# Perceiver block with routed experts: building the additive mask on the Vector engine instead of GpSimd, and the block's closing GpSimd drain

A Trainium2 kernel in raw Bass, reviewed for correctness before it was run.

## The reference

~~~python
import numpy as np
import jax
import jax.numpy as jnp
def _softmax(x, axis=-1):
    return jax.nn.softmax(x, axis=axis)
def _gelu(x):
    return jax.nn.gelu(x, approximate=True)
def _silu(x):
    return jax.nn.silu(x)
def _sigmoid(x):
    return jax.nn.sigmoid(x)
def _layernorm(x, axis=-1, eps=1e-05):
    m = jnp.mean(x, axis=axis, keepdims=True)
    v = jnp.var(x, axis=axis, keepdims=True)
    return (x - m) / jnp.sqrt(v + eps)
def _scatter_add(tgt, idx, src, axis=0):
    return tgt.at[idx].add(src)
def _segment_sum(src, seg, n):
    return jax.ops.segment_sum(src, seg, n)
kernel_name = 'mk_perceiver_d1_seqx_r2_258c3a'
def setup_inputs(seed: int=0):
    np.random.seed(seed)
    _w = jnp.asarray
    def _rec_inputs():
        import jax
        import jax.numpy as jnp
        _rk = jax.random.key(seed)
        x = 7.22e-05 + 1 * jax.random.normal(jax.random.fold_in(_rk, 1), (16, 64, 512), jnp.float32)
        _lenS = 64 - jax.random.randint(jax.random.fold_in(_rk, 7), (16,), 0, max(1, 64 // 4) + 1, jnp.int32)
        _lenS2 = 1601 - jax.random.randint(jax.random.fold_in(_rk, 8), (16,), 0, max(1, 1601 // 4) + 1, jnp.int32)
        _ctx_1024P = jax.random.normal(jax.random.fold_in(_rk, 11), (16, 16, 512), jnp.float32)
        _ctx_1024c = jax.random.dirichlet(jax.random.fold_in(_rk, 511), 0.3 * jnp.ones((16,), jnp.float32), (16, 1601))
        _ctx_1024t = jnp.einsum('bsk,bkd->bsd', _ctx_1024c, _ctx_1024P)
        _ctx_1024t = _ctx_1024t * jax.lax.rsqrt(jnp.mean(jnp.square(_ctx_1024t)) + 1e-12) * 0.953939
        ctx_1024 = 4.13588e-05 + 0.999923 * (_ctx_1024t + 0.3 * jax.random.normal(jax.random.fold_in(_rk, 611), (16, 1601, 512), jnp.float32))
        _validS = jnp.arange(64)[None, :] < _lenS[:, None]
        _validS2 = jnp.arange(1601)[None, :] < _lenS2[:, None]
        _causal = jnp.tril(jnp.ones((64, 64), dtype=bool))
        mask_BxSxS2_ik1 = jnp.where(jnp.broadcast_to(_validS2[:, None, :], (16, 64, 1601)), 1, 0).astype(jnp.int32)
        return (x, ctx_1024, mask_BxSxS2_ik1)
    x, ctx_1024, mask_BxSxS2_ik1 = _rec_inputs()
    def _L0_xattn_setup():
        import jax, jax.numpy as jnp
        import numpy as np
        NEG = -9000000000000000.0
        EPS = 1e-05
        key = jax.random.key(seed)
        k1, k2, k3, k4 = jax.random.split(key, 4)
        B, S, D = (4, 1024, 512)
        q = jax.random.normal(k1, (B, S, D), dtype=jnp.float32)
        k = jax.random.normal(k2, (B, S, D), dtype=jnp.float32)
        v = jax.random.normal(k3, (B, S, D), dtype=jnp.float32)
        mask = jax.random.randint(k4, (B, S, S), 0, 2, dtype=jnp.int32)
        gamma = jnp.ones((D,), dtype=jnp.float32)
        beta = jnp.zeros((D,), dtype=jnp.float32)
        return {'q': q, 'k': k, 'v': v, 'mask': mask, 'gamma': gamma, 'beta': beta}
    _L0_xattn_all = _L0_xattn_setup()
    _L0_xattn_in = {k: v for k, v in _L0_xattn_all.items() if k in ('gamma', 'beta')}
    del _L0_xattn_all
    def _L0_attn_setup():
        import jax, jax.numpy as jnp
        import numpy as np
        B, S, H = (8, 1024, 512)
        key = jax.random.key(seed)
        k1, k2, k3 = jax.random.split(key, 3)
        x = jax.random.normal(k1, (B, S, H), dtype=jnp.float32)
        W_qkv = jax.random.normal(k2, (3 * H, H), dtype=jnp.float32) / np.sqrt(H)
        W_out = jax.random.normal(k3, (H, H), dtype=jnp.float32) / np.sqrt(H)
        return {'x': x, 'W_qkv': W_qkv, 'W_out': W_out}
    _L0_attn_all = _L0_attn_setup()
    _L0_attn_in = {k: v for k, v in _L0_attn_all.items() if k in ('W_qkv', 'W_out')}
    del _L0_attn_all
    def _L0_ffn_setup():
        import jax, jax.numpy as jnp
        import numpy as np
        HIDDEN = 512
        NUM_EXPERTS = 8
        TOP_K = 2
        FFN = 2048
        BATCH, SEQ = (4, 1024)
        key = jax.random.key(seed)
        k_x, k_r, k_w1, k_w2 = jax.random.split(key, 4)
        x = jax.random.normal(k_x, (BATCH, SEQ, HIDDEN), dtype=jnp.float32)
        router_w = jax.random.normal(k_r, (NUM_EXPERTS, HIDDEN), dtype=jnp.float32) * (1.0 / np.sqrt(HIDDEN))
        lim = float(np.sqrt(6.0 / (FFN + HIDDEN)))
        expert_w1 = jax.random.uniform(k_w1, (NUM_EXPERTS, FFN, HIDDEN), dtype=jnp.float32, minval=-lim, maxval=lim)
        expert_w2 = jax.random.uniform(k_w2, (NUM_EXPERTS, HIDDEN, FFN), dtype=jnp.float32, minval=-lim, maxval=lim)
        return {'x': x, 'router_w': router_w, 'expert_w1': expert_w1, 'expert_w2': expert_w2}
    _L0_ffn_all = _L0_ffn_setup()
    _L0_ffn_in = {k: v for k, v in _L0_ffn_all.items() if k in ('router_w', 'expert_w1', 'expert_w2')}
    del _L0_ffn_all
    return {'x': x, 'ctx_1024': ctx_1024, 'mask_BxSxS2_ik1': mask_BxSxS2_ik1, 'L0_xattn_gamma': _L0_xattn_in['gamma'], 'L0_xattn_beta': _L0_xattn_in['beta'], 'L0_attn_W_qkv': _L0_attn_in['W_qkv'], 'L0_attn_W_out': _L0_attn_in['W_out'], 'L0_ffn_router_w': _L0_ffn_in['router_w'], 'L0_ffn_expert_w1': _L0_ffn_in['expert_w1'], 'L0_ffn_expert_w2': _L0_ffn_in['expert_w2']}
def reference(x, ctx_1024, mask_BxSxS2_ik1, L0_xattn_gamma, L0_xattn_beta, L0_attn_W_qkv, L0_attn_W_out, L0_ffn_router_w, L0_ffn_expert_w1, L0_ffn_expert_w2):
    import jax
    import jax.numpy as jnp
    def _L0_xattn_ref(q, k, v, mask, gamma, beta):
        import jax, jax.numpy as jnp
        import numpy as np
        NEG = -9000000000000000.0
        EPS = 1e-05
        d_k = q.shape[-1]
        logits = jnp.einsum('bsd,btd->bst', q, k) / jnp.sqrt(jnp.asarray(d_k, q.dtype))
        logits = jnp.where(mask == 0, jnp.asarray(NEG, logits.dtype), logits)
        attn = jax.nn.softmax(logits, axis=-1)
        x = jnp.einsum('bst,btd->bsd', attn, v)
        mu = jnp.mean(x, axis=-1, keepdims=True)
        var = jnp.mean(jnp.square(x - mu), axis=-1, keepdims=True)
        xhat = (x - mu) * jax.lax.rsqrt(var + EPS)
        return xhat * gamma + beta
    def _L0_attn_ref(x, W_qkv, W_out):
        import jax, jax.numpy as jnp
        import numpy as np
        B, S, H = (8, 1024, 512)
        h = x.shape[-1]
        scale = 1.0 / np.sqrt(h).astype(np.float32)
        y = jnp.einsum('bsh,oh->bso', x, W_qkv).reshape(*x.shape, 3)
        q, k, v = (y[..., 0], y[..., 1], y[..., 2])
        scores = jnp.einsum('bqh,bkh->bqk', q, k) * scale
        attn = jax.nn.softmax(scores, axis=-1)
        ctx = jnp.einsum('bqk,bkh->bqh', attn, v)
        out = jnp.einsum('bsh,oh->bso', ctx, W_out)
        return out
    def _L0_ffn_ref(x, router_w, expert_w1, expert_w2):
        import jax, jax.numpy as jnp
        import numpy as np
        HIDDEN = 512
        NUM_EXPERTS = 8
        TOP_K = 2
        FFN = 2048
        BATCH, SEQ = (4, 1024)
        B, S, D = x.shape
        xf = x.reshape(-1, D)
        scores = xf @ router_w.T
        top_v, top_i = jax.lax.top_k(scores, TOP_K)
        routing_w = jax.nn.softmax(top_v, axis=-1)
        out = jnp.zeros_like(xf)
        for e in range(NUM_EXPERTS):
            w_e = jnp.sum(jnp.where(top_i == e, routing_w, 0.0), axis=-1)
            h = jax.nn.gelu(xf @ expert_w1[e].T, approximate=False)
            out = out + h @ expert_w2[e].T * w_e[:, None]
        return out.reshape(B, S, D)
    x = x + _L0_xattn_ref(_layernorm(x, axis=-1), ctx_1024, ctx_1024, mask_BxSxS2_ik1, L0_xattn_gamma, L0_xattn_beta)
    x = x + _L0_attn_ref(_layernorm(x, axis=-1), L0_attn_W_qkv, L0_attn_W_out)
    x = x + _L0_ffn_ref(_layernorm(x, axis=-1), L0_ffn_router_w, L0_ffn_expert_w1, L0_ffn_expert_w2)
    return x
_drawn_inputs = setup_inputs
def setup_inputs(seed=0):
    import zlib
    import numpy as np
    out = dict(_drawn_inputs(seed))
    spreads = {'L0_xattn_gamma': (1.0, 0.2), 'L0_xattn_beta': (0.0, 0.1)}
    factors = {}
    for name, (base, spread) in spreads.items():
        noise = np.random.default_rng([zlib.crc32(name.encode()), seed]).standard_normal(out[name].shape)
        drawn = base * np.exp(spread * noise) if base else spread * noise
        out[name] = jnp.asarray(drawn.astype(out[name].dtype))
    for name, factor in factors.items():
        out[name] = (out[name] * factor).astype(out[name].dtype)
    return out
~~~

## The kernel before

This version passed the check below.

Parts that the change does not touch are left out, as marked.

~~~python
from contextlib import ExitStack
import concourse.bass as bass
from concourse import mybir
ALU = mybir.AluOpType
ACT = mybir.ActivationFunctionType
AX = mybir.AxisListType
F32 = mybir.dt.float32
F32R = mybir.dt.float32r
I32 = mybir.dt.int32
P = 128
BATCH, SEQ, D = 16, 64, 512
T = 1601
TILES = BATCH * SEQ // P
KC = D // P
BLK = 512
CHUNKS = -(-T // P)
T_REST = T - (CHUNKS - 1) * P
NBLK = -(-T // BLK)
EXPERTS, FFN = 8, 2048
FB = FFN // BLK
FC = FFN // P
WB, WBLK = 2 * FB, KC * BLK
TOP_K = 2
TOKENS = TILES * P
SLOTS = (TOP_K * TOKENS + EXPERTS * (P - 1)) // P
ROOM = TOKENS // P + 1
PLACES = EXPERTS * ROOM
ROW = 16
WIDTHS = (288, 320, 288, 272, 256, 248, 240, 240)
MORE = 15
WIDEST = max(WIDTHS)
KINDS = WIDTHS + (P,)
LAG = 2
RING = 4
COUNT_AT = (5, 9, 13)
UP_BANKS = 3
TURN = 7
SCALE = float(D) ** -0.5
EPS = 1e-5
MASKED = -9000000000000000.0
LIMIT = 2.0 ** 53
HUGE = 3.0e38
GUESS = float(0x5F3759DF - 2 ** 31)
ROOT_SCALE = (1024.0 / 27.0) ** 2
C_ID, C_TRI, C_ONE, C_ME, C_SPARE, C_EXP = 0, P, 2 * P, 3 * P, 3 * P + 1, 3 * P + 2
C_ROOM = C_EXP + EXPERTS
C_SLOT = C_ROOM + EXPERTS
C_END = C_SLOT + SLOTS * EXPERTS
LOADED_TURNED = 3
PV_ORDER = [NBLK - 1] + list(range(NBLK - 1))
BANKS = 4
RESTS = 2
LAST = TILES - 1
def fill_order():
# ... lines 55 to 59 left out
    for n in range(KC):
        yield "wv", 0, n
    yield "qr", 0, 0
    for kind in ("xq", "rest0", "rest1"):
        yield kind, 1, 0
    for n in range(KC):
        yield "vo", 0, n
    for r in range(1, TILES):
        for n in range(NBLK):
            yield "p", r - 1, n
        for kind, t in (("logit", r - 3), ("xn", r - 2), ("qr", r), ("rank", r - 3), ("g", r - 2), ("s", r - 2),
                        ("u", r - 2), ("pt", r - 2), ("out", r - 2), ("xq", r + 1), ("rest0", r + 1),
                        ("rest1", r + 1), ("xr", r - 2)):
# ... lines 73 to 81 left out
FILLS = list(fill_order())
FILL = {key: i for i, key in enumerate(FILLS)}
def by_act(kind, t, n):
    if kind == "pt":
        return t == LAST - 1
    return n % 2 == 0 if kind in ("wq", "wk", "m") else kind not in ("vo", "out", "qr", "logit", "rank")
ACTS = [by_act(kind, t, n) for kind, t, n in FILLS]
def filled_at(kind, t, n=0):
# ... lines 90 to 119 left out
PER_CHUNK = [FC] * len(KINDS)
PER_BLOCK = [WB] * len(KINDS)
PER_WINDOW = [1] * len(KINDS)
PER_TILE = [len(tiles_in(width)) for width in KINDS]
PER_X = [KC] + PER_TILE[1:]
PER_THIRD = [[int(len(tiles_in(width)) > t) for width in KINDS] for t in range(3)]
PER_TURNED = [2 * int(width > 2 * P) for width in KINDS]
PER_TURNED_TILE = [len(tiles_in(width)) * int(width > 2 * P) for width in KINDS]
# ... lines 128 to 136 left out
STATIC = [Window(kind) for kind in range(EXPERTS)]
# ... lines 138 to 149 left out
STATIC_ADDS = [(sum(PER_TILE[:EXPERTS]) + 1 - half) // 2 for half in range(2)]
# ... lines 151 to 155 left out
def build(nc, x, ctx_in, ctx_turned, mask, gamma, beta, w_qkv, w_out, w_router, w1, w2, consts, acc):
    tokens_x = nc.dram_tensor("tokens_x", (TOKENS + P, D), F32, kind="Internal").ap()
    slots_m = nc.dram_tensor("slots_m", (PLACES * P, ROW), F32, kind="Internal").ap()
    with ExitStack() as stack:
        def sb(name, shape, dt=F32):
            return stack.enter_context(nc.sbuf_tensor(name, shape, dt))
        def sem(name):
            return stack.enter_context(nc.semaphore(name))
# ... lines 164 to 170 left out
        with nc.sbuf_tensor("arena", [P, 45704], F32) as arena:
            pass
        with (nc.sbuf_tensor("before_raw", [P, 13312], F32), nc.sbuf_tensor("w_raw_a", [P, 6, WBLK], F32) as w_raw_a,
              nc.sbuf_tensor("w_raw_b", [P, 2, WBLK], F32) as w_raw_b):
            pass
        with (nc.sbuf_tensor("before_values", [P, 2048], F32), nc.sbuf_tensor("values_high", [P, KC, D], F32R) as values_high):
            pass
        with (nc.sbuf_tensor("before_low0", [P, 7680], F32), nc.sbuf_tensor("values_low0", [P, D], F32R) as values_low0):
            pass
        with (nc.sbuf_tensor("before_low1", [P, 40576], F32), nc.sbuf_tensor("values_low1", [P, D], F32R) as values_low1):
            pass
        with (nc.sbuf_tensor("before_low2", [P, 44680], F32), nc.sbuf_tensor("values_low2", [P, 2, D], F32R) as values_low2):
# ... lines 183 to 225 left out
        rw_sb = own_space[:, 2 * P:].rearrange("p (k e) -> p k e", k=KC)
        mask_sb = arena[:, 8192:8192 + T].bitcast(I32)
        bound = arena[:, 9793:9793 + T]
        prob = arena[:, 11394:11394 + T]
        prob_by_row = prob[:, 0:T - T_REST].rearrange("q (b p c) -> q b c p", p=P, c=BLK // P)
# ... lines 231 to 293 left out
        ps = stack.enter_context(nc.psum_tensor("ps", [P, 8 * BLK], F32))
# ... lines 295 to 297 left out
        x_later_in = [sem(f"x_later_in{i}") for i in range(2)]
        id_in, cst_in, gb_in = sem("id_in"), sem("cst_in"), sem("gb_in")
        wq_in, wk_in = [[sem(f"{name}_in{k}") for k in range(KC)] for name in ("wq", "wk")]
        vo_high, xn_high, xn_split = sem("vo_high"), sem("xn_high"), sem("xn_split")
# ... lines 302 to 305 left out
        rest_here = [sem(f"rest_here{i}") for i in range(RESTS)]
        mask_in = sem("mask_in")
        v_own, p_own = sem("v_own"), sem("p_own")
        xq_ready = sem("xq_ready")
        filled = sem("filled")
        copied = {True: sem("copied_by_act"), False: sem("copied_by_dve")}
        scored = sem("scored")
        bound_ready = sem("bound_ready")
        masked = sem("masked")
        negtop_ready = sem("negtop_ready")
        exp_done = sem("exp_done")
        pv_block = sem("pv_block")
        att_read = sem("att_read")
        res1 = sem("res1")
        row_counted = sem("row_counted")
        table_set, zero_out, zeros_set, spare_out = sem("table_set"), sem("zero_out"), sem("zeros_set"), sem("spare_out")
        biased = sem("biased")
        pr_clear = sem("pr_clear")
        xn_ready = sem("xn_ready")
        top_ready = sem("top_ready")
        xn2_ready = sem("xn2_ready")
        picked, ratio_set, ratio_ready = sem("picked"), sem("ratio_set"), sem("ratio_ready")
        gates_ready = sem("gates_ready")
        pos_ready = sem("pos_ready")
        sent, acc_set = sem("sent"), sem("acc_set")
        count_done = sem("count_done")
        places_free = sem("places_free")
        x_out = [sem(f"x_out{i}") for i in range(2)]
        order_ready, more_ready = sem("order_ready"), sem("more_ready")
        row_steps = sem("row_steps")
        m_here = sem("m_here")
        places_listed, early_here, hot_ready = sem("places_listed"), sem("early_here"), sem("hot_ready")
        x_here = [sem(f"x_here{t}") for t in range(3)]
        raw_here = [sem(f"raw_here{j}") for j in range(WB)]
        w_high_ready, w_ready = sem("w_high_ready"), sem("w_ready")
        x_turned, x_high_ready, x_ready = sem("x_turned"), sem("x_high_ready"), sem("x_ready")
        up_done, gelu_done = sem("up_done"), sem("gelu_done")
        h_high_ready, h_ready = sem("h_high_ready"), sem("h_ready")
        down_done, first_tile_done = sem("down_done"), sem("first_tile_done")
        yT_by_act, yT_by_dve = sem("yT_by_act"), sem("yT_by_dve")
        y_turned, y_ready = sem("y_turned"), sem("y_ready")
        added = [sem(f"added{half}") for half in range(2)]
        block = stack.enter_context(nc.Block())
        def in_use(eng):
            return eng.value_load(used[0:1, :], min_val=0, max_val=MORE)
        def load_block(eng, e, j):
            w, n = (w2, j // 2) if j % 2 else (w1, j // 2)
            eng.dma_start(w_raw[j], w[bass.ds(e, 1), :, n * WBLK:(n + 1) * WBLK].rearrange("o p n -> p (o n)")
                          ).then_inc(raw_here[j], 16)
        def wait_past(eng, semaphore, value):
            if not isinstance(value, int) or value > 0:
                eng.wait_ge(semaphore, value)
        def tile_of(j):
            return res[:, j * D:(j + 1) * D]
        def runs(j):
            return 0 <= j < TILES
        def carry_waits(dve):
            dve.memset(small[:, 20:21], 0.0)
        def carry_pool_waits(pool, own, column=22):
            if not isinstance(own.before, int) or own.before + own.n >= 1:
                pool.wait_ge(own.semaphore, own.before + own.n)
            pool.tensor_tensor(small[:, column:column + 1], small[:, 21:22], small[:, 21:22], ALU.add
                               ).then_inc(own.semaphore, 1)
            own.n += 1
        def wait_copied(eng, kind, t, n=0):
            act, count = copied_at(kind, t, n)
            eng.wait_ge(copied[act], count)
        @block.sync
        def _(sp):
            def load_ctx(p, blk):
                if p == LAST:
                    sp.wait_ge(scored, scored_at(LAST, blk))
                elif p >= 1:
                    sp.wait_ge(pv_block, summed_at(p - 1, blk))
# ... lines 380 to 393 left out
            def load_mask(p):
                if p >= 1:
                    sp.wait_ge(bound_ready, p)
                sp.dma_start(mask_sb, mask[p * P:(p + 1) * P, :]).then_inc(mask_in, 16)
            def store_sum(t):
                act, count = copied_at("out", t)
# ... lines 400 to 427 left out
            for r in range(1, TILES):
                if runs(r + 1):
                    for blk in range(NBLK - 1):
                        load_turned(r + 1, blk)
                if runs(r + 2):
                    sp.dma_start(tile_of(r + 2), x[(r + 2) * P:(r + 3) * P, :]).then_inc(x_later_in[r % 2], 16)
                for blk in range(NBLK - 1):
                    load_ctx(r, blk)
                    if blk == 0 and runs(r + 2):
                        load_mask(r + 2)
                if r == LAST:
                    for blk in range(NBLK - 1):
                        sp.wait_ge(pv_block, summed_at(LAST - 1, blk))
                        load_block(sp, 0, 2 * blk)
                        load_block(sp, 0, 2 * blk + 1)
                if runs(r - 2):
                    store_token(r - 2)
            sp.wait_ge(pv_block, summed_at(LAST, 0))
# ... lines 446 to 452 left out
                store_sum(t)
            sp.wait_ge(spare_out, 4 * 16)
            for t in (LAST - 1, LAST):
                store_token(t)
                store_sum(t)
            sp.wait_ge(acc_set, 16 * TILES)
            for par in range(2):
                sp.wait_ge(x_out[par], 16 * (TILES // 2))
            sp.wait_ge(order_ready, 1)
            for w in STATIC[1:]:
                e = sp.value_load(order_i[0:1, w.kind:w.kind + 1], min_val=0, max_val=EXPERTS - 1)
                before = STATIC[w.kind - 1]
                for f in range(FB):
                    sp.wait_ge(up_done, before.at(PER_CHUNK, 4 * f + 4))
                    load_block(sp, e, 2 * f)
                    sp.wait_ge(down_done, before.at(PER_CHUNK, 4 * f + 4))
                    load_block(sp, e, 2 * f + 1)
            sp.wait_ge(more_ready, 1)
            more = in_use(sp)
            with sp.If(more > 0):
                with sp.Fori(0, MORE) as i:
                    with sp.If(more > i):
                        w = Window(EXPERTS, i)
                        e = sp.value_load(more_e[0:1, bass.ds(i, 1)], min_val=0, max_val=EXPERTS - 1)
                        sp.wait_ge(up_done, w.at(PER_CHUNK))
                        sp.wait_ge(down_done, w.at(PER_CHUNK))
                        for j in range(WB):
                            load_block(sp, e, j)
        @block.gpsimd
        def _(pool):
            own = Steps(pool, p_own)
            def bounds(p):
                pool.wait_ge(mask_in, p * 16 + 16)
                if p >= 1:
                    wait_copied(pool, "qr", p - 1)
                carry_pool_waits(pool, own)
                pool.tensor_scalar(bound, mask_sb, 0, MASKED - LIMIT, ALU.is_equal, ALU.mult).then_inc(bound_ready, 1)
            def add_bias(j):
                pool.wait_ge(xq_ready, j + 1)
                carry_pool_waits(pool, own)
                pool.tensor_tensor(tile_of(j), tile_of(j), bet, ALU.add).then_inc(biased, 1)
            def places_kept(t):
                pool.wait_ge(sent, t * (16 * TOP_K))
                if t < LAST:
                    pool.tensor_tensor(small[:, 40 + t:41 + t], small[:, 21:22], small[:, 21:22], ALU.add
                                       ).then_inc(places_free, 1)
            def send(t):
                par = t % 2
                if 1 <= t < LAST:
                    places_kept(t)
                pool.wait_ge(gates_ready, t + 1)
                pool.wait_ge(pos_ready, t + 1)
                carry_pool_waits(pool, own)
                for n in range(TOP_K):
                    where = bass.IndirectOffsetOnAxis(ap=pos[par][:, n:n + 1], axis=0)
                    pool.indirect_dma_start(out=slots_m, out_offset=where, in_=meta[par][:, n, :], in_offset=None
                                            ).then_inc(sent, 16)
            pool.iota(row_no, pattern=[[1, PLACES]], base=0, channel_multiplier=PLACES).then_inc(row_counted, 1)
            own.then_next(pool.memset(small[:, 21:22], 0.0))
            for n in range(2):
                pool.memset(small[:, 24 + n:25 + n], 0.0).then_inc(places_free, 1)
            bounds(0)
            pool.wait_ge(gb_in, 32)
            add_bias(0)
            bounds(1)
            pool.wait_ge(zero_out, 16)
            for r in range(1, TILES):
                add_bias(r)
                if runs(r + 1):
                    bounds(r + 1)
                if runs(r - 3):
                    send(r - 3)
            rows = Steps(pool, row_steps)
            def table(w, row, ring, here):
                n = len(w.tiles)
                pool.dma_start(ahead[ring][:, 0:n, :], slots_m[bass.ds(row, n * P), :].rearrange("(t p) d -> p t d", p=P)
                               ).then_inc(here, 16)
            def gather(w, ring):
                for t, (a, m) in enumerate(w.tiles):
                    carry_pool_waits(pool, rows, 27)
                    pool.indirect_dma_start(
                        out=xg[t][0:m, :], out_offset=None, in_=tokens_x,
                        in_offset=bass.IndirectOffsetOnAxis(ap=ahead[ring][:, t, :].bitcast(I32)[0:m, 1:2], axis=0)
                    ).then_inc(x_here[t], 16)
            def fetch(w, row):
                table(w, row, w.ring, m_here)
                pool.wait_ge(x_turned, w.at(PER_X))
                pool.wait_ge(m_here, w.at(PER_WINDOW, 1) * 16)
                gather(w, w.ring)
            pool.wait_ge(pv_block, summed_at(LAST, PV_ORDER[0]))
            pool.memset(zeros, 0.0).then_inc(zeros_set, 1)
            send(LAST - 2)
            pool.iota(place_no_i, pattern=[[1, WIDTHS[0]]], base=1, channel_multiplier=0).then_inc(places_listed, 1)
            pool.wait_ge(sent, (LAST - 1) * 16 * TOP_K)
            table(STATIC[0], 0, 3, early_here)
            pool.wait_ge(pv_block, NBLK * TILES)
            for par in range(2):
                pool.wait_ge(x_out[par], 16 * (TILES // 2 - 1))
            pool.wait_ge(spare_out, 4 * 16)
            pool.wait_ge(early_here, 16)
            gather(STATIC[0], 3)
# ... lines 554 to 556 left out
            def add(w):
                for half in range(2):
                    wait_past(pool, added[half], adds_before(w, half) * 16)
                for t, (a, m) in enumerate(w.tiles):
                    pool.wait_ge(y_ready, w.at(PER_TILE, t + 1))
                    carry_pool_waits(pool, own)
                    pool.indirect_dma_start(
                        out=acc, out_offset=bass.IndirectOffsetOnAxis(ap=ahead[w.ring][:, t, :].bitcast(I32)[0:m, 1:2],
# ... lines 565 to 591 left out
            for half in range(2):
                pool.wait_ge(added[half], STATIC_ADDS[half] * 16)
        @block.tensor
        def _(pe):
            att_ps = bank(NBLK - 1)
# ... lines 597 to 650 left out
            def rest_scores(p):
                wait_copied(pe, "rest1", p)
                o = open_fill("qr", p)
                for k in range(KC):
                    for b in range(2):
# ... lines 656 to 721 left out
            def weigh(t):
                wait_copied(pe, "pt", t)
                wait_copied(pe, "u", t)
                o = open_fill("out", t)
                pe.matmul(o, prT, uu, start=True, stop=True).then_inc(filled, 1)
            def turn_second(t):
                pe.wait_ge(xn2_ready, t + 1)
# ... lines 729 to 737 left out
            def ranks(t):
                par = t % 2
                pe.wait_ge(picked, t + 1)
                o = open_fill("rank", t)[:, 0:EXPERTS]
                pe.matmul(o, ones, cum[t], start=True, stop=False)
                pe.matmul(o, before_me, both[par], start=False, stop=True).then_inc(filled, 1)
            def first_rows():
                pe.wait_ge(masked, 2 * TILES)
# ... lines 746 to 782 left out
            for r in range(1, TILES):
                turn_prob(r - 1)
                if runs(r - 3):
                    router(r - 3)
                scores(r, 0)
                scores(r, 1)
                if runs(r - 2):
                    turn_first(r - 2)
                scores(r, 2)
                rest_scores(r)
                if runs(r - 3):
                    ranks(r - 3)
                if r == 2:
                    for n in range(KC - 2, KC):
                        wait_copied(pe, "m", 0, n)
                    wait_copied(pe, "vo", 0, KC - 1)
                if runs(r - 2):
                    keys(r - 2)
                sums(r - 1, PV_ORDER[0])
                if runs(r - 2):
                    own_scores(r - 2)
                    values(r - 2)
                sums(r - 1, PV_ORDER[1])
                if runs(r - 2):
                    turn_own_probs(r - 2)
                sums(r - 1, PV_ORDER[2])
                if runs(r - 2):
                    weigh(r - 2)
                sums(r - 1, PV_ORDER[3])
                if runs(r + 1):
                    turn_query(r + 1)
                    turn_rest(r + 1)
                if runs(r - 2):
                    turn_second(r - 2)
            turn_prob(LAST)
# ... lines 818 to 848 left out
            for kind, t, n in FILLS[-BANKS:]:
                wait_copied(pe, kind, t, n)
            pe.matmul(bank(6)[:, 0:EXPERTS], ones, cum[TILES], start=True, stop=True).then_inc(count_done, 1)
            keep_busy(6, bank(TURN))
            def turn_x(w, t):
# ... lines 854 to 942 left out
            with pe.If(more > 0):
                with pe.Fori(0, MORE) as i:
                    with pe.If(more > i):
# ... lines 946 to 951 left out
                        for c in range(FC - LAG, FC):
                            down(w, c)
        @block.scalar
        def _(act):
            def copy_fill(kind, t, dst, n=0, shown=None):
                act.wait_ge(filled, filled_at(kind, t, n))
                o = bank(bank_at(kind, t, n))
                act.copy(dst, shown(o) if shown else o).then_inc(copied[True], 1)
            def by_chunk(o):
                return o.rearrange("p (k t) -> p k t", k=KC)
            def copy_query(p):
                act.wait_ge(filled, filled_at("xq", p))
                act.mul(xqT, by_chunk(bank(bank_at("xq", p))), SCALE).then_inc(copied[True], 1)
            def copy_rest(p):
                for b in range(2):
# ... lines 967 to 982 left out
            def own_exps(t):
# ... lines 984 to 989 left out
                for b in range(2):
                    q = slice(64 * b, 64 * b + 64)
                    e = nc.scalar.activation(pr[q, 64 * b:64 * b + 64], o[q, 64 * b:64 * b + 64], ACT.Exp,
                                             bias=own_negtop[q, :], scale=SCALE, accum_out=own_sum[q, :])
                e.then_inc(copied[True], 1)
            def high_xn(t):
                wait_copied(act, "xn", t)
# ... lines 997 to 1012 left out
            act.dma_start(res[:, D:2 * D], x[P:2 * P, :]).then_inc(x1_in, 16)
            act.dma_start(gam, gamma.partition_broadcast(P)).then_inc(gb_in, 16)
            act.dma_start(bet, beta.partition_broadcast(P)).then_inc(gb_in, 16)
            act.dma_start(rw_sb, w_router.rearrange("p (k e) -> p k e", k=KC)).then_inc(rw_in, 16)
            for n in range(0, KC, 2):
# ... lines 1018 to 1029 left out
            for r in range(1, TILES):
                copy_probs(r - 1)
                if runs(r - 2):
                    copy_fill("xn", r - 2, xnT, shown=by_chunk)
                    high_xn(r - 2)
                if runs(r - 3):
                    gate_exp(r - 3)
                exps(r)
                if runs(r - 2):
                    copy_fill("g", r - 2, gT, shown=by_chunk)
                if runs(r - 2):
                    own_exps(r - 2)
                    copy_fill("u", r - 2, uu)
                if runs(r + 1):
                    load_rest(r + 1)
                if runs(r + 1):
                    copy_query(r + 1)
                    copy_rest(r + 1)
                if runs(r - 2):
                    copy_fill("xr", r - 2, xrT, shown=by_chunk)
            copy_probs(LAST)
# ... lines 1051 to 1112 left out
            with act.If(more > 0):
                with act.Fori(0, MORE) as i:
                    with act.If(more > i):
# ... lines 1116 to 1119 left out
                        for c in range(FC):
                            gelu(w, c)
                            high_h(w, c)
        @block.vector
        def _(dve):
            own = Steps(dve, v_own)
            def rsqrt(variance):
                own.then_next(dve.tensor_scalar(var, variance, EPS, ROOT_SCALE, ALU.add, ALU.mult))
                own.then_next(dve.tensor_scalar(rstd.bitcast(I32), var.bitcast(I32), -0.5, GUESS, ALU.mult, ALU.add))
                own.then_next(dve.scalar_tensor_tensor(out=half, in0=rstd, scalar=rstd, in1=var,
                                                       op0=ALU.mult, op1=ALU.mult))
                own.then_next(dve.scalar_tensor_tensor(out=half, in0=half, scalar=-10.0 / 3.0, in1=half,
                                                       op0=ALU.add, op1=ALU.mult))
                own.then_next(dve.scalar_tensor_tensor(out=rstd, in0=half, scalar=5.0, in1=rstd,
                                                       op0=ALU.add, op1=ALU.mult))
                own.then_next(dve.scalar_tensor_tensor(out=half, in0=rstd, scalar=rstd, in1=var,
                                                       op0=ALU.mult, op1=ALU.mult))
                own.then_next(dve.scalar_tensor_tensor(out=rstd, in0=half, scalar=-64.0 / 3.0, in1=rstd,
                                                       op0=ALU.add, op1=ALU.mult))
            def moments(src):
                carry_waits(dve)
                own.then_next(dve.bn_stats(stats, src))
                carry_waits(dve)
                own.then_next(dve.bn_aggr(mv, stats))
            def normalize(dst, src):
                moments(src)
                rsqrt(mv[:, 1:2])
                return dve.tensor_scalar(dst, src, mv[:, 0:1], rstd, ALU.subtract, ALU.mult)
            def copy_fill(kind, n, dst):
                dve.wait_ge(filled, filled_at(kind, 0, n))
                dve.tensor_copy(dst, bank(bank_at(kind, 0, n))).then_inc(copied[False], 1)
            def queries(p):
                if p < 3:
                    dve.wait_ge((x_in, x1_in, x2_in)[p], 16)
                else:
                    dve.wait_ge(x_later_in[p % 2], (p - 1) // 2 * 16)
                if p >= 1:
                    dve.wait_ge(filled, filled_at("xq", p - 1))
                normalize(xq, tile_of(p)).then_inc(xq_ready, 1)
            def softmax(j):
                dve.wait_ge(bound_ready, j + 1)
                if j >= 1:
                    dve.wait_ge(filled, filled_at("p", j - 1, NBLK - 1))
                for a, b, blk in ((0, 2 * BLK, 1), (2 * BLK, 3 * BLK, 2)):
                    dve.wait_ge(scored, scored_at(j, blk))
                    dve.scalar_tensor_tensor(out=prob[:, a:b], in0=bound[:, a:b], scalar=LIMIT, in1=ps[:, a:b],
                                             op0=ALU.add, op1=ALU.min).then_inc(masked, 1)
                dve.wait_ge(filled, filled_at("qr", j))
                dve.scalar_tensor_tensor(out=prob[:, 3 * BLK:T], in0=bound[:, 3 * BLK:T], scalar=LIMIT,
                                         in1=bank(bank_at("qr", j))[:, 0:T_REST], op0=ALU.add, op1=ALU.min
                                         ).then_inc(copied[False], 1)
                dve.wait_ge(masked, j * 2 + 2)
                wait_copied(dve, "qr", j)
                own.then_next(dve.tensor_reduce(top, prob, AX.X, ALU.max))
                dve.tensor_scalar(negtop[:, j % 2:j % 2 + 1], top, -1.0, None, ALU.mult).then_inc(negtop_ready, 1)
            def attended(j):
                dve.wait_ge(exp_done, j + 1)
                own.then_next(dve.reciprocal(inv, rowsum[:, j % 2:j % 2 + 1]))
                dve.wait_ge(pv_block, j * NBLK + NBLK)
                moments(bank(NBLK - 1))
                own.then_next(dve.tensor_scalar(var, mv[:, 1:2], inv, inv, ALU.mult, ALU.mult))
                rsqrt(var)
                own.then_next(dve.tensor_tensor(rstd, rstd, inv, ALU.mult))
                if j == 0:
                    dve.wait_ge(filled, filled_at("vo", 0, KC - 1))
                else:
                    dve.wait_ge(filled, filled_at("xn", j - 1))
                dve.scalar_tensor_tensor(out=att, in0=bank(NBLK - 1), scalar=mv[:, 0:1], in1=gam,
                                         op0=ALU.subtract, op1=ALU.mult).then_inc(att_read, 1)
                dve.wait_ge(att_read, j + 1)
                dve.wait_ge(biased, j + 1)
                dve.scalar_tensor_tensor(out=tile_of(j), in0=att, scalar=rstd, in1=tile_of(j),
                                         op0=ALU.mult, op1=ALU.add).then_inc(res1, 1)
            def first_norm(t):
                dve.wait_ge(res1, t + 1)
                if t == 0:
                    dve.wait_ge(filled, filled_at("vo", 0, KC - 1))
                if t >= 1:
                    dve.wait_ge(filled, filled_at("xn", t - 1))
                normalize(xn, tile_of(t)).then_inc(xn_ready, 1)
            def tops(t):
                dve.wait_ge(filled, filled_at("s", t))
                o = bank(bank_at("s", t))
                for b in range(2):
                    q = slice(64 * b, 64 * b + 64)
                    own.then_next(dve.tensor_reduce(own_top[q, :], o[q, 64 * b:64 * b + 64], AX.X, ALU.max))
                dve.tensor_scalar(own_negtop, own_top, -SCALE, None, ALU.mult).then_inc(top_ready, 1)
            def own_sums(t):
                wait_copied(dve, "s", t)
                own.then_next(dve.reciprocal(own_inv, own_sum))
            def copy_pt(t):
                own_sums(t)
                dve.wait_ge(filled, filled_at("pt", t))
                dve.tensor_copy(prT, bank(bank_at("pt", t))[:, 0:P]).then_inc(copied[False], 1)
            def low_xn(t):
                dve.wait_ge(xn_high, t + 1)
# ... lines 1216 to 1226 left out
            def route_first(t):
# ... lines 1228 to 1232 left out
                for n in range(TOP_K):
# ... lines 1234 to 1236 left out
                    own.then_next(dve.scalar_tensor_tensor(out=tmp, in0=src, scalar=best[:, n:n + 1], in1=expert_key,
                                                           op0=ALU.is_equal, op1=ALU.mult))
                    own.then_next(dve.tensor_reduce(low, tmp, AX.X, ALU.min))
                    own.then_next(dve.tensor_scalar(pick[par][n], tmp, low, None, ALU.is_equal))
                    if n == 0:
                        own.then_next(dve.scalar_tensor_tensor(out=logit2, in0=pick[par][0], scalar=-HUGE, in1=logit,
# ... lines 1243 to 1263 left out
                dve.tensor_copy(pos[par], posf).then_inc(pos_ready, 1)
            def hot_places(t):
                par = t % 2
                dve.wait_ge(filled, filled_at("rank", t))
                own.then_next(dve.scalar_tensor_tensor(out=hot_place[par], in0=bank(bank_at("rank", t))[:, 0:1], scalar=1.0,
                                                       in1=both[par][:, 0:1], op0=ALU.add, op1=ALU.mult))
                dve.tensor_scalar(hot[par], place_no, hot_place[par], None, ALU.is_equal).then_inc(hot_ready, 1)
            def split_low(w, j):
                dve.wait_ge(w_high_ready, w.at(PER_BLOCK, j + 1))
                dve.tensor_tensor(w_low[j], w_raw[j], w_high[j].bitcast(F32), ALU.subtract).then_inc(w_ready, 1)
            own.then_next(dve.memset(nobody, 0.0))
            for meta_row in meta:
                dve.memset(meta_row, 0.0)
            dve.wait_ge(row_counted, 1)
            own.then_next(dve.tensor_scalar(row_no, row_no, P - 1, None, ALU.bitwise_and))
            dve.tensor_scalar(nobody[:, :, 1].bitcast(I32), row_no, float(TOKENS), None, ALU.add
                              ).then_inc(table_set, 1)
            dve.memset(pr, 0.0).then_inc(pr_clear, 1)
            own.then_next(dve.memset(cum[0], 0.0))
            for kind, dst in (("wq", turned_q), ("wk", turned_k)):
                for n in range(1, KC, 2):
                    copy_fill(kind, n, dst[:, n, :])
            queries(0)
            for n in range(1, KC, 2):
                copy_fill("m", n, scores_w[:, n, :])
            dve.wait_ge(cst_in, 16)
            own.then_next(dve.tensor_copy(token, me))
            own.then_next(dve.tensor_scalar(room_row, room_at, float(ROOM * P) / TOKENS, None, ALU.mult))
            for p in range(EXPERTS):
                own.then_next(dve.memset(capacity[:, p:p + 1], float(WIDTHS[p])))
            queries(1)
            softmax(0)
            for n in range(KC):
                dve.wait_ge(vo_high, n + 1)
                dve.tensor_tensor(values_low[n], bank(bank_at("vo", 0, n)), values_high[:, n, :].bitcast(F32), ALU.subtract
                                  ).then_inc(copied[False], 1)
            for r in range(1, TILES):
                if runs(r - 3):
                    route_first(r - 3)
                softmax(r)
                if runs(r - 2):
                    low_xn(r - 2)
                if runs(r - 3):
                    gates(r - 3)
                    route_second(r - 3)
                if runs(r - 2):
                    tops(r - 2)
                if runs(r + 1):
                    queries(r + 1)
                if runs(r - 2):
                    copy_pt(r - 2)
                    second_norm(r - 2)
                attended(r - 1)
                first_norm(r - 1)
            route_first(LAST - 2)
            split_low(STATIC[0], 0)
            low_xn(LAST - 1)
            gates(LAST - 2)
            route_second(LAST - 2)
            attended(LAST)
            tops(LAST - 1)
            first_norm(LAST)
            own_sums(LAST - 1)
            low_xn(LAST)
            second_norm(LAST - 1)
            tops(LAST)
            dve.wait_ge(places_listed, 1)
            own.then_next(dve.tensor_copy(place_no, place_no_i))
            copy_pt(LAST)
            second_norm(LAST)
            route_first(LAST - 1)
            route_first(LAST)
            hot_places(LAST - 1)
            hot_places(LAST)
            route_second(LAST - 1)
            route_second(LAST)
            gates(LAST - 1)
            for k in range(KC):
                dve.wait_ge(x_high_ready, k + 1)
                dve.tensor_tensor(xT_parts[0][1][:, k, 0:WIDTHS[0]], bank(k)[:, 0:WIDTHS[0]],
# ... lines 1344 to 1349 left out
            def count_order():
# ... lines 1351 to 1356 left out
                own.then_next(dve.tensor_tensor(pairs, place.unsqueeze(1).to_broadcast(by_pair),
                                                slot_no[:, 0:EXPERTS, :], ALU.is_equal))
                own.then_next(dve.tensor_tensor(pairs2, pairs, expert_key.unsqueeze(1).to_broadcast(by_pair), ALU.mult))
                own.then_next(dve.tensor_reduce(order_f, pairs2, AX.X, ALU.add))
# ... lines 1361 to 1467 left out
def kernel(x, ctx_1024, mask_BxSxS2_ik1, L0_xattn_gamma, L0_xattn_beta, L0_attn_W_qkv, L0_attn_W_out,
# ... lines 1469 to 1499 left out
    args = [nc.dram_tensor(k, v.shape, mybir.dt.from_np(v.dtype), kind="ExternalInput").ap() for k, v in a.items()]
    out = nc.dram_tensor("out_0", (TOKENS + P, D), F32, kind="ExternalOutput").ap()
# ... lines 1502 to 1505 left out
~~~

## The change

The additive mask for the cross-attention softmax is now built on the Vector engine, ahead of the softmax that consumes it. This leaves GpSimd with bias adds, sends, gathers and scatters. The wait GpSimd needed before overwriting `bound` disappears, because reader and writer are now on one engine, which already waits for those reads in `softmax`. Vector takes its own wait for gamma, and the block is opened with `no_gpsimd_drain=True` to shorten the tail, since GpSimd already waits for its last accumulating DMAs.

~~~diff
--- before.py
+++ after.py
@@ -344,9 +344,9 @@
         down_done, first_tile_done = sem("down_done"), sem("first_tile_done")
         yT_by_act, yT_by_dve = sem("yT_by_act"), sem("yT_by_dve")
         y_turned, y_ready = sem("y_turned"), sem("y_ready")
         added = [sem(f"added{half}") for half in range(2)]
-        block = stack.enter_context(nc.Block())
+        block = stack.enter_context(nc.Block(no_gpsimd_drain=True))
         def in_use(eng):
             return eng.value_load(used[0:1, :], min_val=0, max_val=MORE)
         def load_block(eng, e, j):
             w, n = (w2, j // 2) if j % 2 else (w1, j // 2)
@@ -480,14 +480,8 @@
                             load_block(sp, e, j)
         @block.gpsimd
         def _(pool):
             own = Steps(pool, p_own)
-            def bounds(p):
-                pool.wait_ge(mask_in, p * 16 + 16)
-                if p >= 1:
-                    wait_copied(pool, "qr", p - 1)
-                carry_pool_waits(pool, own)
-                pool.tensor_scalar(bound, mask_sb, 0, MASKED - LIMIT, ALU.is_equal, ALU.mult).then_inc(bound_ready, 1)
             def add_bias(j):
                 pool.wait_ge(xq_ready, j + 1)
                 carry_pool_waits(pool, own)
                 pool.tensor_tensor(tile_of(j), tile_of(j), bet, ALU.add).then_inc(biased, 1)
@@ -510,17 +504,13 @@
             pool.iota(row_no, pattern=[[1, PLACES]], base=0, channel_multiplier=PLACES).then_inc(row_counted, 1)
             own.then_next(pool.memset(small[:, 21:22], 0.0))
             for n in range(2):
                 pool.memset(small[:, 24 + n:25 + n], 0.0).then_inc(places_free, 1)
-            bounds(0)
             pool.wait_ge(gb_in, 32)
             add_bias(0)
-            bounds(1)
             pool.wait_ge(zero_out, 16)
             for r in range(1, TILES):
                 add_bias(r)
-                if runs(r + 1):
-                    bounds(r + 1)
                 if runs(r - 3):
                     send(r - 3)
             rows = Steps(pool, row_steps)
             def table(w, row, ring, here):
@@ -1155,8 +1145,11 @@
                     dve.wait_ge(x_later_in[p % 2], (p - 1) // 2 * 16)
                 if p >= 1:
                     dve.wait_ge(filled, filled_at("xq", p - 1))
                 normalize(xq, tile_of(p)).then_inc(xq_ready, 1)
+            def bounds(j):
+                dve.wait_ge(mask_in, j * 16 + 16)
+                dve.tensor_scalar(bound, mask_sb, 0, MASKED - LIMIT, ALU.is_equal, ALU.mult).then_inc(bound_ready, 1)
             def softmax(j):
                 dve.wait_ge(bound_ready, j + 1)
                 if j >= 1:
                     dve.wait_ge(filled, filled_at("p", j - 1, NBLK - 1))
@@ -1180,8 +1173,9 @@
                 own.then_next(dve.tensor_scalar(var, mv[:, 1:2], inv, inv, ALU.mult, ALU.mult))
                 rsqrt(var)
                 own.then_next(dve.tensor_tensor(rstd, rstd, inv, ALU.mult))
                 if j == 0:
+                    dve.wait_ge(gb_in, 32)
                     dve.wait_ge(filled, filled_at("vo", 0, KC - 1))
                 else:
                     dve.wait_ge(filled, filled_at("xn", j - 1))
                 dve.scalar_tensor_tensor(out=att, in0=bank(NBLK - 1), scalar=mv[:, 0:1], in1=gam,
@@ -1291,9 +1285,11 @@
             own.then_next(dve.tensor_scalar(room_row, room_at, float(ROOM * P) / TOKENS, None, ALU.mult))
             for p in range(EXPERTS):
                 own.then_next(dve.memset(capacity[:, p:p + 1], float(WIDTHS[p])))
             queries(1)
+            bounds(0)
             softmax(0)
+            bounds(1)
             for n in range(KC):
                 dve.wait_ge(vo_high, n + 1)
                 dve.tensor_tensor(values_low[n], bank(bank_at("vo", 0, n)), values_high[:, n, :].bitcast(F32), ALU.subtract
                                   ).then_inc(copied[False], 1)
@@ -1308,8 +1304,9 @@
                     route_second(r - 3)
                 if runs(r - 2):
                     tops(r - 2)
                 if runs(r + 1):
+                    bounds(r + 1)
                     queries(r + 1)
                 if runs(r - 2):
                     copy_pt(r - 2)
                     second_norm(r - 2)
~~~

## The check

The check is the build for the chip, then a run in the instruction-level simulator with its race detector on. The run must end, and the outputs must be finite and agree with the reference within bounds. The ways it can end:

A. it passes
B. a data race: two accesses to the same memory (SBUF, PSUM or DRAM) that nothing orders, a PSUM bank conflict among them
C. a semaphore race: a wait that different increments can meet, or an increment or clear that is not ordered with a wait and can change what the wait sees
D. deadlock or hang: instructions wait on each other for ever, whether the build finds the cycle, the simulator stops, or the run times out
E. NaN or inf turns up in an output or on the way
F. wrong values: finite, but they differ from the reference by more than the check allows
G. a read of memory that was never written or still holds another tile's data, or an access out of bounds
H. the build refuses the kernel: no space, an operand or instruction that the hardware rules do not allow, or a check of the builder such as low-precision accumulation
I. the chip stops the program with an error

## The review, before the run

There are 8 tiles (16·64/128). `bounds` runs as 0, 1, then `r + 1` for r = 1..6, which makes eight calls. `bound_ready` therefore ends at 8, and `softmax(7)` asks for 8.

**`bound`, read after write.** Both accesses are on Vector. The Trainium skill's Vector engine page says the drain between operations does not make a same-engine read-after-write safe. `softmax` keeps `dve.wait_ge(bound_ready, j + 1)`, so the order is explicit.

**`bound`, write after read.** The old `wait_copied(pool, "qr", p - 1)` is gone. `softmax(j)` itself waits `masked, j * 2 + 2` and `wait_copied(dve, "qr", j)` before its reduce. Those cover all three reads of `bound`. `bounds(1)` follows `softmax(0)` and `bounds(r + 1)` follows `softmax(r)`, so this is safe.

**`mask_sb`.** `load_mask(p)` still waits `bound_ready` ≥ p, which now counts completed Vector reads. Only one mask DMA is in flight at a time, so `mask_in` ≥ 16j+16 can only be met by load j.

**Deadlock in the loop.** Vector now blocks on `mask_in`.
- `bounds(r + 1)` at trip r needs `load_mask(r + 1)`, which SP issues in trip r-1.
- That load sits behind `load_ctx(r - 1, 0)`, which needs a TensorE sum of trip r-1, and behind `bound_ready` ≥ r+1, which is `bounds(r)` in Vector's trip r-1.
- There is a full trip of slack. For r = 1, load 2 comes from SP's prelude and needs only `bounds(1)`. The old code also made that wait for `softmax(0)`'s last mask operation.

**Deadlock in the prelude.** This is the doubtful place.
- `bounds(0)` used to need only mask 0. It now follows `cst_in`, the odd `wq`/`wk`/`m` copies and `queries(1)`, which needs `x1_in` and the `xq` 0 fill.
- SP's `load_mask(1)` waits for it. If SP queued the constants, x tile 0 or the query/key weights behind `load_mask(1)`, the two would wait on each other.
- That part of SP is not shown. Those loads feed the earliest work while mask 1 is first needed after `softmax(0)`, so they very likely come first. `x1_in`, gamma and beta are on the Scalar queue.

**Order lost through `bound_ready`.** The old signal also carried GpSimd's knowledge to Vector.
- `gb_in`: `att` reads `gam` before it waits on `biased`. The new `dve.wait_ge(gb_in, 32)` at j == 0 restores this for both 16-count DMAs.
- `zero_out`: `bound_ready` used to carry it to Vector at `softmax(2)`, while `biased` ≥ 2 carries it at `attended(1)`. This matters only if `nobody` shares space with something first written in between. The layout is not shown, so some doubt remains.
- `meta` reuse has its own semaphore, `places_free`, which in the loop covers `pos` too.
- SP now inherits Vector's clock, which includes what `qr` gave before.

**GpSimd after the removal.** `add_bias` still waits `gb_in` and `xq_ready`. `send` still waits `gates_ready` and `pos_ready`. The step counter is relative, so fewer steps shift nothing. Late reuse of the mask region follows the `p` fills of the last tile, which imply `softmax(7)` finished.

**Missing drain.** GpSimd ends with `pool.wait_ge(added[half], STATIC_ADDS[half] * 16)`, so the static accumulating writes to the output have landed. The optional extra windows are not fully shown.

**Operands and numerics.** Vector already takes int32 inputs, for example `row_no`. The mask is 0/1, so `is_equal` is exact in fp32. `MASKED - LIMIT` is unchanged, and an unmasked element still gives `LIMIT` under the min. Input and output are both [128, 1601] in SBUF. The instruction may contend with GpSimd for the shared port, which costs time only.

The place that deserves the least trust is where `load_mask(1)` stands in SP's prelude, followed by what shares memory with `nobody`.

A 79%, B 7%, C 2%, D 7%, E 1%, F 1%, G 1%, H 2%, I 0%

Forecast: A

## The result

The version passed the check. It also gave the right result on a Trainium2 chip.

## An earlier try

An earlier version of this change failed with a data race:

~~~text
RaceCondition: Single-core race (core 0)
READ(arena) without proper synchronization with prior op WRITE(arena) that updates gb_in to 16, but this READ only waited on gb_in >= 0. The prior op is SDMA packets on HWDGE queue of Activation (qActDynamicHW) engines 0,1,2,3,4,5,6,7,8,9,10,11,12,13,14,15 (#3 on engine 0).
Prior Instruction I-6450 : ACT DMACopy out=[dt.float32@arena_set+41088:[[45704, 128], [1, 512]]] in=[dt.float32@in_gamma_set:[[0, 128], [1, 512]]] queue=qActDynamicHW mode=Copy oob_is_err=True cce_op=AluOpType.bypass single_packet=False ant_dge_precooked=True  update:S[gb_in]+=16
Current Instruction I-8078 : DVE TensorScalarPtr wait:S[filled]>=27 out=[dt.float32@arena_set+4096:[[45704, 128], [1, 512]]] in=[dt.float32@ps_set+1536:[[4096, 128], [1, 512]], dt.float32@small_set+6:[[64, 128], [1, 1]], dt.float32@arena_set+41088:[[45704, 128], [1, 512]]] op0=AluOpType.subtract reverse0=False op1=AluOpType.mult reverse1=False apply_transpose=False is_tensor_scalar_addr=False is_scalar_tensor_tensor=True is_tensor_tensor_scan=False negate_second_output=False  update:S[att_read]++1
~~~

From that version to this one:

~~~diff
--- before.py
+++ after.py
@@ -1168,18 +1168,19 @@
             def attended(j):
                 dve.wait_ge(exp_done, j + 1)
                 own.then_next(dve.reciprocal(inv, rowsum[:, j % 2:j % 2 + 1]))
                 dve.wait_ge(pv_block, j * NBLK + NBLK)
                 moments(bank(NBLK - 1))
                 own.then_next(dve.tensor_scalar(var, mv[:, 1:2], inv, inv, ALU.mult, ALU.mult))
                 rsqrt(var)
                 own.then_next(dve.tensor_tensor(rstd, rstd, inv, ALU.mult))
                 if j == 0:
+                    dve.wait_ge(gb_in, 32)
                     dve.wait_ge(filled, filled_at("vo", 0, KC - 1))
                 else:
                     dve.wait_ge(filled, filled_at("xn", j - 1))
                 dve.scalar_tensor_tensor(out=att, in0=bank(NBLK - 1), scalar=mv[:, 0:1], in1=gam,
                                          op0=ALU.subtract, op1=ALU.mult).then_inc(att_read, 1)
                 dve.wait_ge(att_read, j + 1)
                 dve.wait_ge(biased, j + 1)
                 dve.scalar_tensor_tensor(out=tile_of(j), in0=att, scalar=rstd, in1=tile_of(j),
                                          op0=ALU.mult, op1=ALU.add).then_inc(res1, 1)
~~~

## Which parts matter

Each of these was run through the same check:

- the change without its part at lines 348 to 348 (from `block = stack.enter_context(nc.Block())`) of the kernel before: passed the check
- the change without its part at lines 484 to 489 (from `def bounds(p):`) of the kernel before: passed the check

## Why

**Gamma decides this case.** In the kernel before, GpSimd ran `pool.wait_ge(gb_in, 32)`, then `add_bias(0)`, then `bounds(1)`. The increment that `bounds(1)` put on `bound_ready` therefore came after gamma had landed. Vector waits for `bound_ready` of 2 in `softmax(1)`, in trip r = 1, and `attended(0)` follows in that trip. So the mask signal also ordered the read of `gam`, though no line said so.

Once `bounds` runs on Vector, `bound_ready` comes from Vector itself and says nothing about `gb_in`. The wait `dve.wait_ge(biased, j + 1)` would carry it, but it stands after the `att` instruction that reads `gam`. The earlier try failed there: the tool reports a READ that "only waited on gb_in >= 0". The only change from that try is `dve.wait_ge(gb_in, 32)` under `j == 0`, and this version passed. The count 32 covers both DMAs on the semaphore, gamma and beta at 16 each. Later tiles follow on the same queue.

**`bound`.** Writer and reader share an engine, and `dve.wait_ge(bound_ready, j + 1)` still orders the write before the read. For tile 0, where `softmax(0)` directly follows `bounds(0)`, dropping that wait would leave, in the code shown, only program order, which a skill page says is not enough for a same-engine read-after-write (not run here).

The overwrite is safe because `softmax(j)` waits for `masked` at `j * 2 + 2` and for the `qr` copy, and these are its three reads of `bound`. `bounds(1)` stands after `softmax(0)`, and `bounds(r + 1)` after `softmax(r)`. Moved ahead of that softmax, it would give it the next tile's mask, and the `bound_ready` wait would still be met (not run).

**`mask_sb`.** `load_mask(p)` waits for `bound_ready` of p, which is `bounds(p - 1)` complete. Eight calls of `bounds`, 0 and 1 before Vector's loop and 2 to 7 for r = 1 to 6, meet eight loads: 3 to 7 in SP's loop and 0 to 2 in SP's prelude, which is left out.

**Progress.** In the loop, `bounds(r + 1)` in Vector's trip r waits for a load that SP issues in its trip r - 1 for r ≥ 2. That load waits for `bounds(r)`, which stands before it on Vector: in trip r - 1. It also stands behind `load_ctx(r - 1, 0)`, which needs a TensorE sum of trip r - 1. Nothing shown there waits on Vector's trip r. For r = 1 the load is issued before SP's loop and needs `bounds(1)`. The run ended, so the part of SP's prelude that is left out does not close a cycle either.

**Values.** The `tensor_scalar` keeps its operands, constants and operations; only the engine differs. The check found the outputs within bounds.

**The two parts left out in turn.** With `nc.Block()` restored, the change still passed, so the pass does not depend on `no_gpsimd_drain=True`; with the flag it passed too. For the static windows the code gives a reason: GpSimd ends on `pool.wait_ge(added[half], STATIC_ADDS[half] * 16)`. With GpSimd's `bounds` definition left in place it also passed, as expected, since its calls are gone and the definition is dead code.

**Not settled.** No run separates the placement of `bounds(0)`, `bounds(1)` and `bounds(r + 1)`. Whether the optional windows under `more > 0` ran with the drain off is not shown. Memory shared with `nobody`, and so the loss of `zero_out`'s order through `bound_ready`, was cleared by the runs, not by code that is shown. No timing is given.

## On a chip

The version also gave the right result on a Trainium2 chip, so correctness there rests on that run. What also stays open is time: the Trainium skill's SBUF page says a Vector instruction in a 2-port mode can block GpSimd on the shared port, and no timing of the moved mask instruction is shown.

## The review in hindsight

The forecast was right. The step that decided it is under "Order lost through `bound_ready`": "`att` reads `gam` before it waits on `biased`. The new `dve.wait_ge(gb_in, 32)` at j == 0 restores this for both 16-count DMAs." That is the exact race on which the earlier try failed; the added wait pointed to it, and the review explained from code order why the wait is needed.

The write-after-read step on `bound` was also sound. It named the waits in `softmax` that replace GpSimd's removed wait on `qr`, and then the order of the calls.

The review put least trust in `load_mask(1)` in SP's prelude and in what shares memory with `nobody`. Both depended on lines left out, the doubt was marked as such, and the run cleared them. On the drain, it gave the closing `added` waits as the reason, and the run with `nc.Block()` restored shows the pass does not turn on that flag. No real flaw needs naming.

## What to carry to other kernels

When work moves from one engine to another, list every wait the old engine made before it raised its signal, because any reader of that signal may have relied on those waits as well. Here the mask's `bound_ready` silently carried `gb_in` to Vector, and the move lost it until an explicit wait was added. For each such order, check that the remaining wait stands before the read, not after it, as `biased` does. Keep the semaphore wait even when writer and reader end up on the same Vector queue, since a skill page says program order does not make that read safe.
